# A change to a kernel

A Trainium2 kernel in raw Bass for eight cores. Each change is traced through the code before it is run; then its result is given, and at the end why.

## The inputs

From the reference program:

~~~python
kernel_name = 'mk_seq_postln_d1_jaxref_1024_b21275'
def setup_inputs(seed: int = 0):
    np.random.seed(seed)
    _w = jnp.asarray
    def _L0_attn_setup():
        import jax, jax.numpy as jnp
        import numpy as np
        B, S, D, K = (4, 4096, 1024, 64)
        key = jax.random.key(seed)
        kx, kq, kk, kv, ko = jax.random.split(key, 5)
        scale = 1.0 / np.sqrt(D)
        return {'x': jax.random.normal(kx, (B, S, D), dtype=jnp.float32), 'Wq': jax.random.uniform(kq, (K, D), dtype=jnp.float32, minval=-scale, maxval=scale), 'Wk': jax.random.uniform(kk, (K, D), dtype=jnp.float32, minval=-scale, maxval=scale), 'Wv': jax.random.uniform(kv, (K, D), dtype=jnp.float32, minval=-scale, maxval=scale), 'Wo': jax.random.uniform(ko, (D, K), dtype=jnp.float32, minval=-1.0 / np.sqrt(K), maxval=1.0 / np.sqrt(K))}
    _L0_attn_in = _L0_attn_setup()
    def _L0_ffn_setup():
        import jax, jax.numpy as jnp
        import numpy as np
        B, S, H, E, K, F = (4, 2048, 1024, 8, 512, 4096)
        key = jax.random.key(seed)
        k0, k1, k2, k3 = jax.random.split(key, 4)
        sc = lambda d: 1.0 / np.sqrt(d).astype(np.float32)
        return {'x': jax.random.normal(k0, (B, S, H), jnp.float32), 'Wg': jax.random.normal(k1, (E, H), jnp.float32) * sc(H), 'W1': jax.random.normal(k2, (E, H, F), jnp.float32) * sc(H), 'b1': jnp.zeros((E, F), jnp.float32), 'W2': jax.random.normal(k3, (E, F, H), jnp.float32) * sc(F), 'b2': jnp.zeros((E, H), jnp.float32)}
    _L0_ffn_in = _L0_ffn_setup()
    _d = {
        "L0_attn_x": _L0_attn_in["x"],
        "L0_attn_Wq": _L0_attn_in["Wq"],
        "L0_attn_Wk": _L0_attn_in["Wk"],
        "L0_attn_Wv": _L0_attn_in["Wv"],
        "L0_attn_Wo": _L0_attn_in["Wo"],
        "L0_ffn_Wg": _L0_ffn_in["Wg"],
        "L0_ffn_W1": _L0_ffn_in["W1"],
        "L0_ffn_b1": _L0_ffn_in["b1"],
        "L0_ffn_W2": _L0_ffn_in["W2"],
        "L0_ffn_b2": _L0_ffn_in["b2"],
    }
    _x0 = _d["L0_attn_x"]
    _d["L0_attn_x"] = jax.random.normal(jax.random.fold_in(jax.random.key(seed), 1), (8, 2048, 1024), dtype=_x0.dtype)
    del _x0
    return _d
~~~

## The kernel

This version passes the check below. Parts that the changes do not touch are left out, as marked.

~~~python
import numpy as np
import ml_dtypes
import concourse.bass as bass
import concourse.mybir as mybir
from concourse.bass_utils import run_bass_kernel_spmd
from contextlib import ExitStack
F32 = mybir.dt.float32
BF16 = mybir.dt.bfloat16
I32 = mybir.dt.int32
AF = mybir.ActivationFunctionType
ALU = mybir.AluOpType
IOA = bass.IndirectOffsetOnAxis
AX = mybir.AxisListType.X
S = 2048
D = 1024
HT = 8
E = 8
F = 4096
FT = 32
QD = 64
KSEL = 512
NCH = S // 128
NG = 4
NS = KSEL // 128
EPS = 1e-5
ROUNDS = 10
RING = 14
NPC = 16
T_FFN = FT + 2 * (3 + NS)
V_FFN = 2 * NS
S_ORDER = [[0, 1, 2, 3], [2, 3, 0, 1]]
AM_OFF = [0, 512, 896, 1152]
EARLY = 6
def piece_done(gi):
    e, k = divmod(gi, NPC)
    if k < 8:
        return e * T_FFN + 4 * (k + 1)
    hh, q = divmod(k - 8, 4)
    base = e * T_FFN + FT + hh * (3 + NS)
    return base + (q + 1 if q < 3 else 3 + NS)
def out_done(e, hh, i):
    return e * T_FFN + FT + hh * (3 + NS) + 3 + i + 1
def build_program():
    nc = bass.Bass("TRN2", target_bir_lowering=False)
    def din(name, shape, dt=F32):
        return nc.dram_tensor(name, shape, dt, kind="ExternalInput").ap()
# ... lines 47 to 59 left out
    out_d = nc.dram_tensor("out", [S, D], F32, kind="ExternalOutput").ap()
    x1acc = nc.dram_tensor("x1acc", [S, D], F32, kind="Internal").ap()
    x1bf = nc.dram_tensor("x1bf", [S, D], BF16, kind="Internal").ap()
    with ExitStack() as st_:
        def sb(name, shape, dt=F32):
            return st_.enter_context(nc.sbuf_tensor(name, shape, dt))
        def sem(name):
            return st_.enter_context(nc.semaphore(name))
# ... lines 68 to 71 left out
        outsb = sb("outsb", [128, NS, D], F32)
        pick_a = sb("pick_a", [128, NCH, 128], BF16)
        def h1T(k_):
            return big0[:, k_ * KSEL:(k_ + 1) * KSEL]
# ... lines 76 to 79 left out
        def two_slots(i):
            return ring[:, i:i + 2, :].rearrange("p s f -> p (s f)").bitcast(F32)
        xn = [outsb[:]] + [two_slots(i).rearrange("p (c d) -> p c d", d=D)
                           for i in (8, 10, 12)]
        x2 = ring[:, 0:8, :].rearrange("p s f -> p (s f)").bitcast(F32).rearrange(
# ... lines 85 to 114 left out
        kbias = sb("kbias", [1, 128], BF16)
        ones_b = sb("ones_b", [1, 128], BF16)
        deneps = sb("deneps", [128, NCH])
        rden = sb("rden", [128, NCH])
# ... lines 119 to 153 left out
        gsum = sb("gsum", [128, NS])
        G2 = [sb(f"G{i}", [128, NS]) for i in range(2)]
        idx2 = [sb(f"idx{i}", [128, NS], I32) for i in range(2)]
        b1f = sb("b1f", [128, E, FT])
        b2bf2 = [sb(f"b2bf{i}", [1, D], BF16) for i in range(2)]
        cb = sb("cb_s", [128, 1060], BF16)
        cf = sb("cf_s", [128, 138])
# ... lines 161 to 164 left out
        before = cb[:, 768:896]
# ... lines 166 to 169 left out
        C_EPS = cf[:, 136:137]
        C_NEG = cf[0:QD, 137:138]
# ... lines 172 to 176 left out
        bank = [st_.enter_context(nc.psum_tensor(f"bank{i}", [128, 512], F32))
# ... lines 178 to 182 left out
        ps_ex = [bank[5][:].bitcast(BF16), bank[6][:].bitcast(BF16)]
        PS4 = [bank[2], bank[3], bank[0], bank[1]]
        s_wkvq = sem("s_wkvq")
        s_xT = [sem(f"s_xT{g}") for g in range(NG)]
        s_xn = [sem(f"s_xn{g}") for g in range(NG)]
        s_cst = sem("s_cst")
        s_wsm = sem("s_wsm")
# ... lines 190 to 212 left out
        s_numb = sem("s_numb")
        s_st = sem("s_st")
        s_kvs = sem("s_kvs")
        s_gd = sem("s_gd")
        s_lgx = sem("s_lgx")
        s_del = sem("s_del")
        s_x1p = sem("s_x1p")
        s_sq = sem("s_sq")
        s_var = sem("s_var")
        s_ln = sem("s_ln")
        s_rstd = sem("s_rstd")
        s_nmr = sem("s_nmr")
        s_lgm = sem("s_lgm")
        s_esm = sem("s_esm")
        s_sm = sem("s_sm")
        s_norm = sem("s_norm")
        s_x1b = sem("s_x1b")
        s_x1st = sem("s_x1st")
        s_probT = sem("s_probT")
        s_cnt = sem("s_cnt")
        s_sum = sem("s_sum")
        s_tot = sem("s_tot")
        s_base = sem("s_base")
        s_slot = sem("s_slot")
        s_slotT = sem("s_slotT")
        s_pick = sem("s_pick")
        s_disp = sem("s_disp")
        s_idx = sem("s_idx")
        s_gat = sem("s_gat")
        s_ext = sem("s_ext")
        s_exe = sem("s_exe")
        s_wld = [sem(f"s_wld{i}") for i in range(RING)]
        s_b2p = [sem("s_b2a"), sem("s_b2b")]
        s_tffn = sem("s_tffn")
        s_vffn = sem("s_vffn")
        s_affn = sem("s_affn")
        s_gsc = sem("s_gsc")
        s_x2ld = [sem(f"s_x2ld{i}") for i in range(NCH)]
        s_var2 = sem("s_var2")
        s_ln2 = sem("s_ln2")
        s_rstd2 = sem("s_rstd2")
        s_shift2 = sem("s_shift2")
        s_norm2 = sem("s_norm2")
        s_ost = sem("s_ost")
        s_vself = sem("s_vself")
        block = st_.enter_context(nc.Block())
        @block.sync
        def _(sync):
            def load_xT(g):
                if g >= 2:
                    sync.wait_ge(s_gx, g - 1)
                sync.dma_start(out=xTf[g % 2].rearrange("p k t -> p (k t)"),
                               in_=xT_d[g]).then_inc(s_xT[g], 16)
            def load_xn(g):
                sync.dma_start(
                    out=xn[g],
                    in_=x_d[512 * g:512 * (g + 1), :].rearrange("(c p) d -> p c d", p=128),
                ).then_inc(s_xn[g], 16)
            sync.dma_start(out=wkvq_f, in_=wkvq_d).then_inc(s_wkvq, 16)
            load_xT(0)
            load_xT(1)
            load_xn(0)
            load_xT(2)
            load_xn(1)
            load_xT(3)
            load_xn(2)
            load_xn(3)
            for g in range(NG):
                sync.wait_ge(s_norm, 4 * (g + 1))
                sync.dma_start(
                    out=x1acc[512 * g:512 * (g + 1), :].rearrange("(c p) d -> p c d", p=128),
                    in_=xn[g]).then_inc(s_x1st, 16)
            sync.wait_ge(s_gsc, 16 * NS * E)
            for c in range(NCH):
                sync.dma_start(out=x2[:, c, :],
                               in_=x1acc[128 * c:128 * (c + 1), :]).then_inc(s_x2ld[c], 16)
            for c in range(NCH):
                sync.wait_ge(s_norm2, c + 1)
                sync.dma_start(out=out_d[128 * c:128 * (c + 1), :],
                               in_=x2[:, c, :]).then_inc(s_ost, 16)
            sync.wait_ge(s_ost, 16 * NCH)
        @block.gpsimd
        def _(gpsimd):
            def wload(gi):
                e, k = divmod(gi, NPC)
                if gi >= RING:
                    gpsimd.wait_ge(s_tffn, piece_done(gi - RING))
                src = w1_d[e, k] if k < 8 else w2_d[e, (k - 8) // 4, (k - 8) % 4]
                gpsimd.dma_start(out=ring[:, gi % RING, :],
                                 in_=src).then_inc(s_wld[gi % RING], 16)
            def gathers(e):
                gpsimd.wait_ge(s_idx, e + 1)
                if e > 0:
                    gpsimd.wait_ge(s_ext, NS * e)
                for sN in range(NS):
                    gpsimd.indirect_dma_start(
                        exg[:, sN, :], None,
                        x1bf, IOA(idx2[e % 2][:, sN:sN + 1], 0),
                    ).then_inc(s_gat, 16)
            def b2load(e):
                if e >= 2:
                    gpsimd.wait_ge(s_tffn, out_done(e - 2, 1, NS - 1))
                gpsimd.dma_start(out=b2bf2[e % 2][:],
                                 in_=b2_d[e:e + 1, :]).then_inc(s_b2p[e % 2], 16)
            def scatter_adds(e):
                if e > 0:
                    gpsimd.wait_ge(s_gsc, 16 * NS * e)
                gpsimd.wait_ge(s_vffn, e * V_FFN + V_FFN)
                for sN in range(NS):
                    gpsimd.indirect_dma_start(
                        x1acc, IOA(idx2[e % 2][:, sN:sN + 1], 0),
                        outsb[:, sN, :], None,
                        compute_op=ALU.add,
                    ).then_inc(s_gsc, 16)
            gpsimd.wait_ge(s_woT, 16)
            gpsimd.tensor_copy(woT_b, woT_f).then_inc(s_woTb, 1)
            b2load(0)
            b2load(1)
            for g in range(NG):
                gpsimd.wait_ge(s_nmr, g + 1)
                for c in range(4 * g, 4 * g + 4):
                    gpsimd.tensor_scalar(xn[g][:, c % 4, :], xn[g][:, c % 4, :],
                                         rstd1[:, c:c + 1], nmr1[:, c:c + 1],
                                         ALU.mult, ALU.add).then_inc(s_norm, 1)
                gpsimd.wait_ge(s_norm, 4 * (g + 1))
                gpsimd.dma_start(
                    out=x1bf[512 * g:512 * (g + 1), :].rearrange("(c p) d -> p c d", p=128),
                    in_=xn[g]).then_inc(s_x1b, 16)
                if g == 1:
                    gpsimd.wait_ge(s_xn[3], 16)
                if g >= 1:
                    wload(2 * g - 2)
                    wload(2 * g - 1)
            gpsimd.wait_ge(s_x1b, 16 * NG)
            gathers(0)
            wload(6)
            wload(7)
            gpsimd.wait_ge(s_x1st, 16 * NG)
            for gi in range(8, RING):
                wload(gi)
            for gi in range(RING, E * NPC):
                e, k = divmod(gi - RING, NPC)
                wload(gi)
                if k == 0 and e > 0:
                    scatter_adds(e - 1)
                if k == 3 and e + 1 < E:
                    gathers(e + 1)
                if k == 12 and e + 2 < E:
                    b2load(e + 2)
            scatter_adds(E - 1)
        @block.tensor
        def _(tensor):
            def t_kvq(g):
                xb = xTb[g % 2]
                tensor.wait_ge(s_xTb, g + 1)
                if g > 0:
                    tensor.wait_ge(s_feat, 2 * g - 1)
                    tensor.wait_ge(s_vb, g)
                tensor.matmul(bank[0][:], kbias[:], one_row[:], start=True, stop=False)
                for kt in range(HT):
                    mm = tensor.matmul(bank[0][:], wkvq_b[:, kt, 0:128], xb[:, kt, :],
                                       start=False, stop=(kt == HT - 1))
                mm.then_inc(s_kv, 1)
                if g > 0:
                    tensor.wait_ge(s_feat, 2 * g)
                tensor.matmul(bank[1][0:QD, :], ones_b[0:1, 0:QD], one_row[:],
                              start=True, stop=False)
                for kt in range(HT):
                    mm = tensor.matmul(bank[1][0:QD, :], wkvq_b[:, kt, 128:192], xb[:, kt, :],
                                       start=False, stop=(kt == HT - 1))
                mm.then_inc(s_q, 1)
            def t_gate(g):
                if g > 0:
                    tensor.wait_ge(s_part, g)
                for kt in range(HT):
                    r = 32 * (kt % 4)
                    mm = tensor.matmul(bank[2][r:r + 32, :], wg_c[:, kt, :],
                                       xTf[g % 2][:, kt, :],
                                       start=(kt < 4), stop=(kt >= 4))
                mm.then_inc(s_gx, 1)
            tensor.wait_ge(s_init, 1)
            tensor.wait_ge(s_wb, 1)
            t_kvq(0)
            tensor.wait_ge(s_wgs, 1)
            tensor.matmul(bank[7][:, 0:32], mean_w, wg_s[:],
                          start=True, stop=True).then_inc(s_wgm, 1)
            tensor.wait_ge(s_wgc, 1)
            for kt in range(HT):
                mm = tensor.matmul(bank[7][0:QD, 64:72], woN_f[:, kt, :], wg_c[:, kt, 0:E],
                                   start=(kt == 0), stop=(kt == HT - 1))
            mm.then_inc(s_gw, 1)
            t_gate(0)
            for g in range(NG):
                tensor.wait_ge(s_feat, 2 * g + 2)
                tensor.wait_ge(s_vb, g + 1)
                if g > 0:
                    tensor.wait_ge(s_lgx, g)
                else:
                    tensor.wait_ge(s_gwe, 1)
                    tensor.wait_ge(s_cst, 48)
                for c in range(4):
                    mm = tensor.transpose(kvt_ps[:, 128 * c:128 * (c + 1)],
                                          KVb[:, 128 * c:128 * (c + 1)], identb)
                mm.then_inc(s_kvt, 1)
                if g > 0:
                    tensor.wait_ge(s_x1p, 4 * g - 1)
                for j in range(4):
# ... lines 420 to 422 left out
                    tensor.matmul(bank[3 + j % 2][:, 0:n], KVb[0:QD, 128 * j:128 * (j + 1)],
                                  Qb[g % 2][:, 128 * j:512],
                                  start=True, stop=True).then_inc(s_am, 1)
                if g + 1 < NG:
                    t_kvq(g + 1)
                    t_gate(g + 1)
                if g > 0:
                    tensor.wait_ge(s_x1p, 4 * g)
                    tensor.wait_ge(s_kvs, g)
                    tensor.matmul(bank[5][0:QD + 1, :], kv_b[:], Qb[g % 2],
                                  start=True, stop=False)
                tensor.wait_ge(s_kvts, g + 1)
                tensor.wait_ge(s_amb, 4 * g + 4)
                for j in range(4):
                    n = 128 * (4 - j)
                    mm = tensor.matmul(bank[5][0:QD + 1, 128 * j:512], kvt[:, j, 64:129],
                                       amb[:, AM_OFF[j]:AM_OFF[j] + n],
                                       start=(g == 0 and j == 0), stop=(j == 3))
                mm.then_inc(s_num, 1)
                for c in range(4):
                    mm = tensor.matmul(bank[7][0:QD, 0:QD + 1], kvt[:, c, 0:QD],
                                       kvt[:, c, 64:129], start=(c == 0), stop=(c == 3))
                mm.then_inc(s_st, 1)
                tensor.wait_ge(s_kvs, g + 1)
                tensor.wait_ge(s_numf, g + 1)
                tensor.wait_ge(s_part, g + 1)
                for c in range(4):
                    tensor.matmul(gd_ps[:, c, :], num_f[:, 128 * c:128 * (c + 1)], gw_e[:],
                                  start=True, stop=True)
                    mm = tensor.matmul(xg_ps[:, c, :], part[g % 2][:, 128 * c:128 * (c + 1)],
                                       sel32, start=True, stop=True)
                mm.then_inc(s_gd, 1)
                tensor.wait_ge(s_numb, g + 1)
                if g == 0:
                    tensor.wait_ge(s_woTb, 1)
                for c in range(4):
                    if c >= 2:
                        tensor.wait_ge(s_x1p, 4 * g + c - 1)
                    b = 3 if c % 2 == 0 else 5
                    tensor.matmul(bank[b][:], num_b[:, 128 * c:128 * (c + 1)],
                                  woT_b[:, 0:512], start=True, stop=True)
                    tensor.matmul(bank[b + 1][:], num_b[:, 128 * c:128 * (c + 1)],
                                  woT_b[:, 512:1024], start=True, stop=True).then_inc(s_del, 1)
            tensor.wait_ge(s_sm, NG)
            tensor.transpose(bank[2][:, 0:128], sm_sb[:].rearrange("p c e -> p (c e)"),
                             identf).then_inc(s_probT, 1)
            for r in range(ROUNDS):
                tensor.wait_ge(s_cnt, r + 1)
                tensor.matmul(bank[3][:, 0:8], same, cnt[:],
                              start=True, stop=True).then_inc(s_sum, 1)
            tensor.wait_ge(s_tot, 1)
            tensor.matmul(bank[3][:, 0:2], before, tot[:], start=True, stop=True)
            tensor.matmul(bank[3][:, 2:4], same, tot[:],
                          start=True, stop=True).then_inc(s_base, 1)
            tensor.wait_ge(s_slot, 1)
            tensor.transpose(bank[2][:, 0:128], slot_t, identf).then_inc(s_slotT, 1)
            def t_dispatch(e):
                tensor.wait_ge(s_pick, e + 1)
                for c in range(NCH):
                    mm = tensor.matmul(ps_gd, pick_a[:, c, :],
                                       pay[:, c, :, :].rearrange("p s v -> p (s v)"),
                                       start=(c == 0), stop=(c == NCH - 1))
                mm.then_inc(s_disp, 1)
            def t_exT(e, sN):
                if sN == 0:
                    tensor.wait_ge(s_gat, 16 * NS * (e + 1))
                if NS * e + sN >= 2:
                    tensor.wait_ge(s_exe, NS * e + sN - 1)
                for kt in range(HT):
                    mm = tensor.transpose(ps_ex[sN % 2][:, 128 * kt:128 * (kt + 1)],
                                          exg[:, sN, 128 * kt:128 * (kt + 1)], identb)
                mm.then_inc(s_ext, 1)
            t_dispatch(0)
            for sN in range(NS):
                t_exT(0, sN)
            for e in range(E):
                AB = e * FT
                VB = e * V_FFN
                tensor.wait_ge(s_exe, NS * (e + 1))
                for g8 in range(8):
                    if g8 == 2 and e + 1 < E:
                        t_dispatch(e + 1)
                    gi = e * NPC + g8
                    tensor.wait_ge(s_wld[gi % RING], 16 * (gi // RING + 1))
                    for jj in range(4):
                        kk = g8 * 4 + jj
                        if AB + kk - 1 > 0:
                            tensor.wait_ge(s_affn, AB + kk - 1)
                        if kk < 2 and e > 0:
                            tensor.wait_ge(s_vffn, VB - 4 + kk + 1)
                        for kt in range(HT):
                            mm = tensor.matmul(bank[kk % 2][:],
                                               slot[gi % RING][:, kt, 128 * jj:128 * (jj + 1)],
                                               exT2[e % 2][:, kt * KSEL:(kt + 1) * KSEL],
                                               start=(kt == 0), stop=(kt == HT - 1))
                        mm.then_inc(s_tffn, 1)
                tensor.wait_ge(s_b2p[e % 2], 16 * (e // 2 + 1))
                if e > 0:
                    tensor.wait_ge(s_vffn, VB)
                for hh in range(2):
                    for q in range(4):
                        gi = e * NPC + 8 + 4 * hh + q
                        tensor.wait_ge(s_wld[gi % RING], 16 * (gi // RING + 1))
                        if hh == 0:
                            tensor.wait_ge(s_affn, AB + 8 * (q + 1))
                        for i in range(NS):
                            sN = S_ORDER[hh][i] if q == 3 else i
                            if hh == 0 and q == 0 and sN == 2:
                                tensor.wait_ge(s_affn, AB + FT)
                            if hh == 1 and q == 0:
                                tensor.wait_ge(s_vffn, VB + sN + 1)
                            for f in range(8):
                                mm = tensor.matmul(PS4[sN][:],
                                                   h1T(8 * q + f)[:, 128 * sN:128 * (sN + 1)],
                                                   slot[gi % RING][:, f, :],
                                                   start=(q == 0 and f == 0), stop=False)
                            if q == 3:
                                mm = tensor.matmul(PS4[sN][:], ones_b[:],
                                                   b2bf2[e % 2][0:1, 512 * hh:512 * (hh + 1)],
                                                   start=False, stop=True)
                                mm.then_inc(s_tffn, 1)
                        if q < 3:
                            mm.then_inc(s_tffn, 1)
                        if hh == 1 and e + 1 < E:
                            t_exT(e + 1, q)
        @block.vector
        def _(vector):
            vcnt = [0]
            def vg(ins):
                ins.then_inc(s_vself, 1)
                vcnt[0] += 1
                vector.wait_ge(s_vself, vcnt[0])
            def cast_xT(g):
                vector.wait_ge(s_xT[g], 16)
                if g >= 2:
                    vector.wait_ge(s_q, g - 1)
                vector.tensor_copy(xTb[g % 2], xTf[g % 2]).then_inc(s_xTb, 1)
            def feats(g):
                vector.wait_ge(s_exp, 2 * g + 1)
                if g > 0:
                    vector.wait_ge(s_am, 4 * g)
                vector.scalar_tensor_tensor(KVb[0:QD, :], exp_k, 1.0, bank[0][0:QD, :],
                                            ALU.min, ALU.max).then_inc(s_feat, 1)
                vector.wait_ge(s_exp, 2 * g + 2)
                vector.scalar_tensor_tensor(Qb[g % 2], exp_q, 1.0, bank[1][0:QD, :],
                                            ALU.min, ALU.max).then_inc(s_feat, 1)
            def stats_a(g):
                cs = slice(4 * g, 4 * g + 4)
                vg(vector.tensor_tensor(mean1[:, cs], sums[:, cs, 0], sums[:, cs, 1], ALU.add))
                vg(vector.tensor_scalar_mul(mean1[:, cs], mean1[:, cs], 1.0 / D))
                vg(vector.tensor_tensor(msq1[:, cs], mean1[:, cs], mean1[:, cs], ALU.mult))
                vector.wait_ge(s_sq, 4 * g + 4)
                vector.scalar_tensor_tensor(var1[:, cs], ssq[:, cs], 1.0 / D, msq1[:, cs],
                                            ALU.mult, ALU.subtract).then_inc(s_var, 1)
            def stats_b(g):
                cs = slice(4 * g, 4 * g + 4)
                vector.wait_ge(s_rstd, g + 1)
                vector.scalar_tensor_tensor(nmr1[:, cs], mean1[:, cs], -1.0, rstd1[:, cs],
                                            ALU.mult, ALU.mult).then_inc(s_nmr, 1)
                vg(vector.tensor_tensor(
                    lg[:, cs, :], lgx[:, cs, :],
                    rstd1[:, cs].unsqueeze(2).broadcast_to((128, 4, E)), ALU.mult))
                vg(vector.reduce_max(lmax[:, cs].unsqueeze(2), lg[:, cs, :], AX))
                vector.tensor_tensor(
# ... lines 587 to 589 left out
            def stats_c(g):
                cs = slice(4 * g, 4 * g + 4)
                vector.wait_ge(s_esm, g + 1)
                vg(vector.reduce_sum(esum[:, cs].unsqueeze(2), e_sb[:, cs, :], AX))
                vg(vector.reciprocal(erec[:, cs], esum[:, cs]))
                vector.tensor_tensor(
                    sm_sb[:, cs, :], e_sb[:, cs, :],
                    erec[:, cs].unsqueeze(2).broadcast_to((128, 4, E)),
                    ALU.mult).then_inc(s_sm, 1)
            vector.memset(one_row[:], 1.0)
            vector.memset(ones_b[:], 1.0)
            vector.memset(kbias[:, 0:QD], 1.0)
            vector.memset(kbias[:, QD:128], 0.0)
# ... lines 603 to 625 left out
            vector.wait_ge(s_cst, 48)
            for g in range(NG):
                cs = slice(4 * g, 4 * g + 4)
                for j in range(4):
                    n = 128 * (4 - j)
                    vector.wait_ge(s_am, 4 * g + j + 1)
                    vector.tensor_tensor(amb[:, AM_OFF[j]:AM_OFF[j] + n],
                                         bank[3 + j % 2][:, 0:n], cmask[:, 0:n],
                                         ALU.mult).then_inc(s_amb, 1)
                if g > 0:
                    stats_b(g - 1)
                if g + 1 < NG:
                    feats(g + 1)
                vector.wait_ge(s_numf, g + 1)
                vector.tensor_copy(num_b, num_f[0:QD, :]).then_inc(s_numb, 1)
                vector.wait_ge(s_st, g + 1)
                vg(vector.tensor_tensor(state_f[:], state_f[:], bank[7][0:QD, 0:QD + 1],
                                        ALU.add))
                vector.tensor_copy(kv_b[:], state_f[:]).then_inc(s_kvs, 1)
                vector.wait_ge(s_gd, g + 1)
                vg(vector.tensor_scalar_add(deneps[:, cs].unsqueeze(2), gd_ps[:, :, 8:9], 1e-6))
                vg(vector.reciprocal(rden[:, cs], deneps[:, cs]))
                vg(vector.tensor_tensor(
                    gdr[:, cs, :], gd_ps[:, :, 0:E],
                    rden[:, cs].unsqueeze(2).broadcast_to((128, 4, E)), ALU.mult))
                vector.tensor_tensor(lgx[:, cs, :], gdr[:, cs, :], xg_ps,
                                     ALU.add).then_inc(s_lgx, 1)
                vector.wait_ge(s_xn[g], 16)
                for c in range(4):
                    cc = 4 * g + c
                    b = 3 if c % 2 == 0 else 5
                    vector.wait_ge(s_del, cc + 1)
                    vector.scalar_tensor_tensor(
                        xn[g][:, c, 0:512], bank[b][:], rden[:, cc:cc + 1],
                        xn[g][:, c, 0:512], ALU.mult, ALU.add,
                        accum_out=sums[:, cc, 0:1])
                    vector.scalar_tensor_tensor(
                        xn[g][:, c, 512:1024], bank[b + 1][:], rden[:, cc:cc + 1],
                        xn[g][:, c, 512:1024], ALU.mult, ALU.add,
                        accum_out=sums[:, cc, 1:2]).then_inc(s_x1p, 1)
                if g + 2 < NG:
                    cast_xT(g + 2)
                if g > 0:
                    stats_c(g - 1)
                vector.wait_ge(s_x1p, 4 * g + 4)
                stats_a(g)
            stats_b(NG - 1)
            stats_c(NG - 1)
            vector.wait_ge(s_sm, NG)
            vg(vector.tensor_copy(gsplit[:, :, :, 0], sm_sb[:]))
            vg(vector.tensor_tensor(gres, sm_sb[:], gsplit[:, :, :, 0], ALU.subtract))
            vector.wait_ge(s_probT, 1)
            vg(vector.tensor_copy(prob, bank[2][:, 0:128]))
            for r in range(ROUNDS):
                vg(vector.tensor_tensor(cand[:], thr[:].bitcast(I32).broadcast_to((128, 8)),
                                        step_s[:, r, :], ALU.bitwise_or))
                with nc.allow_low_precision(reason="counts up to 128 are exact in bf16"):
                    for k in range(1, 8):
                        ins = vector.tensor_scalar(ge[:, k - 1, :], prob,
                                                   cand[:, k:k + 1].bitcast(F32), None,
                                                   ALU.is_ge, ALU.add,
                                                   accum_out=cnt[:, k:k + 1])
                ins.then_inc(s_cnt, 1)
                vector.wait_ge(s_sum, r + 1)
                vg(vector.scalar_tensor_tensor(kept[:], bank[3][:, 0:8], float(KSEL),
                                               cand[:].bitcast(F32),
                                               ALU.is_ge, ALU.mult))
                vg(vector.reduce_max(thr[:], kept[:], AX))
            with nc.allow_low_precision(reason="counts up to 128 are exact in bf16"):
                vector.tensor_scalar(gt, prob, thr[:], None, ALU.is_gt, ALU.add,
                                     accum_out=tot[:, 0:1])
                vector.tensor_scalar(eq, prob, thr[:], None, ALU.is_equal, ALU.add,
                                     accum_out=tot[:, 1:2]).then_inc(s_tot, 1)
            vector.wait_ge(s_tot, 1)
            vector.tensor_tensor_scan(gt_run, gt, zero[:], 0.0, ALU.add, ALU.add)
            vg(vector.tensor_tensor_scan(eq_run, eq, zero[:], 0.0, ALU.add, ALU.add))
            vector.wait_ge(s_base, 1)
            vg(vector.tensor_copy(base[:], bank[3][:, 0:4]))
            vector.tensor_scalar_add(base[:, 0:1], base[:, 0:1], -4097.0)
            vg(vector.scalar_tensor_tensor(base[:, 1:2], base[:, 1:2], -4097.0,
                                           base[:, 2:3], ALU.add, ALU.add))
            vector.scalar_tensor_tensor(gt, gt_run, base[:, 0:1], gt,
                                        ALU.add, ALU.mult)
            vg(vector.scalar_tensor_tensor(eq, eq_run, base[:, 1:2], eq,
                                           ALU.add, ALU.mult))
            vector.scalar_tensor_tensor(slot_t, gt, 4096.0, eq,
                                        ALU.add, ALU.add).then_inc(s_slot, 1)
            vg(vector.tensor_copy(gsplit[:, :, :, 1], gres))
            vg(vector.tensor_tensor(gsplit[:, :, :, 2], gres, gsplit[:, :, :, 1],
# ... lines 715 to 723 left out
            def picks(e):
                if e > 0:
                    vector.wait_ge(s_disp, e)
                vector.tensor_tensor(
                    pick_a[:],
                    slot_a[:, :, e].unsqueeze(2).broadcast_to((128, NCH, 128)),
                    iota_s[:, 0:128].unsqueeze(1).broadcast_to((128, NCH, 128)),
                    ALU.is_equal)
                vg(vector.tensor_tensor(
                    pick_b[:],
                    slot_b[:, :, e].unsqueeze(2).broadcast_to((128, NCH, NS)),
                    iota_s[:, 128:128 + NS].unsqueeze(1).broadcast_to((128, NCH, NS)),
                    ALU.is_equal))
                vector.tensor_tensor(
                    pay[:, :, :, 0:2],
                    pick_b[:].unsqueeze(3).broadcast_to((128, NCH, NS, 2)),
                    ids_sb.unsqueeze(2).broadcast_to((128, NCH, NS, 2)),
                    ALU.mult)
                vector.tensor_tensor(
                    pay[:, :, :, 2:5],
                    pick_b[:].unsqueeze(3).broadcast_to((128, NCH, NS, 3)),
                    gsplit[:, :, e, :].unsqueeze(2).broadcast_to((128, NCH, NS, 3)),
                    ALU.mult).then_inc(s_pick, 1)
            def slots_of(e):
                if e >= 2:
                    vector.wait_ge(s_gsc, 16 * NS * (e - 1))
                vector.wait_ge(s_disp, e + 1)
                vg(vector.tensor_copy(dg[:].rearrange("p s v -> p (s v)"), ps_gd))
                vector.scalar_tensor_tensor(idx2[e % 2][:], dg[:, :, 1], 128.0,
                                            dg[:, :, 0], ALU.mult,
                                            ALU.add).then_inc(s_idx, 1)
                vg(vector.tensor_tensor(gsum[:], dg[:, :, 2], dg[:, :, 3], ALU.add))
                vg(vector.tensor_tensor(G2[e % 2][:], gsum[:], dg[:, :, 4], ALU.add))
            picks(0)
            slots_of(0)
            for e in range(E):
                if e + 1 < E:
                    picks(e + 1)
                    slots_of(e + 1)
                for hh in range(2):
                    for i in range(NS):
                        sN = S_ORDER[hh][i]
                        if hh == 0 and i == 0 and e > 0:
                            vector.wait_ge(s_gsc, 16 * NS * e)
                        vector.wait_ge(s_tffn, out_done(e, hh, i))
                        vector.tensor_scalar(outsb[:, sN, 512 * hh:512 * (hh + 1)],
                                             PS4[sN][:], G2[e % 2][:, sN:sN + 1],
                                             None, ALU.mult).then_inc(s_vffn, 1)
            def stats2(c):
                vector.wait_ge(s_x2ld[c], 16)
                vector.bn_stats(half_st[:, c, 0:6], x2[:, c, 0:512])
                vg(vector.bn_stats(half_st[:, c, 6:12], x2[:, c, 512:1024]))
                vector.bn_aggr(mv[:, c, :], half_st[:, c, :]).then_inc(s_var2, 1)
            stats2(0)
            for c in range(NCH):
                if c + 1 < NCH:
                    stats2(c + 1)
                vector.wait_ge(s_rstd2, c + 1)
                vector.scalar_tensor_tensor(shift2[:, c:c + 1], mv[:, c, 0:1], -1.0,
                                            rstd2[:, c:c + 1], ALU.mult,
                                            ALU.mult).then_inc(s_shift2, 1)
        @block.scalar
        def _(scalar):
            scalar.dma_start(out=wg_f.rearrange("p k e -> p (k e)"),
                             in_=wg_d).then_inc(s_wsm, 16)
            scalar.dma_start(out=cf[:], in_=cf_d).then_inc(s_cst, 16)
            scalar.dma_start(out=woN_f.rearrange("p k m -> p (k m)"),
                             in_=woN_d).then_inc(s_wsm, 16)
            scalar.dma_start(out=cb[:], in_=cb_d).then_inc(s_cst, 16)
            scalar.dma_start(out=woT_f, in_=woT_d).then_inc(s_woT, 16)
            scalar.dma_start(out=step_s[:].rearrange("p r k -> p (r k)"),
                             in_=step_d).then_inc(s_cst, 16)
            scalar.dma_start(out=b1f[:].rearrange("p e f -> p (e f)"),
                             in_=b1_d).then_inc(s_wsm, 16)
            def exps(g):
                scalar.wait_ge(s_kv, g + 1)
                if g > 0:
                    scalar.wait_ge(s_feat, 2 * g)
                scalar.activation(exp_k, bank[0][0:QD, :], AF.Exp,
                                  bias=C_NEG).then_inc(s_exp, 1)
                if g > 0:
# ... lines 805 to 810 left out
            def parts(g):
                scalar.wait_ge(s_gx, g + 1)
                if g >= 2:
                    scalar.wait_ge(s_gd, g - 1)
                scalar.activation(part[g % 2], bank[2][:], AF.Copy).then_inc(s_part, 1)
            def e_soft(g):
                cs = slice(4 * g, 4 * g + 4)
                scalar.wait_ge(s_lgm, g + 1)
                scalar.activation(e_sb[:, cs, :], lg[:, cs, :], AF.Exp).then_inc(s_esm, 1)
            scalar.wait_ge(s_cst, 48)
            exps(0)
            parts(0)
            for g in range(NG):
                cs = slice(4 * g, 4 * g + 4)
                scalar.wait_ge(s_kvt, g + 1)
                if g > 0:
                    scalar.wait_ge(s_st, g)
                scalar.activation(kvt[:, :, 0:128],
                                  kvt_ps.rearrange("p (c m) -> p c m", c=4),
                                  AF.Copy).then_inc(s_kvts, 1)
                if g + 1 < NG:
                    exps(g + 1)
                scalar.wait_ge(s_num, g + 1)
                scalar.activation(num_f, bank[5][0:QD + 1, :], AF.Copy).then_inc(s_numf, 1)
                if g + 1 < NG:
                    parts(g + 1)
                if g > 0:
# ... lines 838 to 849 left out
                scalar.activation(rstd1[:, cs], ln1[:, cs], AF.Exp,
                                  scale=-0.5).then_inc(s_rstd, 1)
            e_soft(NG - 1)
            def a_exT(e):
                for sN in range(NS):
                    scalar.wait_ge(s_ext, NS * e + sN + 1)
                    scalar.activation(
                        exT2[e % 2][:].rearrange("p (k s) -> p k s", k=HT)[
                            :, :, 128 * sN:128 * (sN + 1)],
                        ps_ex[sN % 2].rearrange("p (k s) -> p k s", k=HT),
                        AF.Copy).then_inc(s_exe, 1)
            a_exT(0)
            scalar.wait_ge(s_wsm, 48)
            for e in range(E):
                for kk in range(FT):
                    scalar.wait_ge(s_tffn, e * T_FFN + kk + 1)
                    scalar.activation(h1T(kk), bank[kk % 2][:], AF.Gelu_apprx_tanh,
                                      bias=b1f[:, e, kk:kk + 1]).then_inc(s_affn, 1)
                if e + 1 < E:
                    a_exT(e + 1)
            def rstd_of(c):
                scalar.wait_ge(s_var2, c + 1)
                scalar.activation(lnv[:, c:c + 1], mv[:, c, 1:2], AF.Ln,
                                  bias=C_EPS).then_inc(s_ln2, 1)
                scalar.wait_ge(s_ln2, c + 1)
                scalar.activation(rstd2[:, c:c + 1], lnv[:, c:c + 1], AF.Exp,
                                  scale=-0.5).then_inc(s_rstd2, 1)
# ... lines 877 to 885 left out
def _consts():
    i = np.arange(128)
    bf = ml_dtypes.bfloat16
    triu = (i[:, None] <= i[None, :]).astype(np.float32)
    cmask = np.concatenate([triu, np.ones((128, 384), np.float32)], axis=1)
    same = i[:, None] % E == i[None, :] % E
    before = same & (i[:, None] // E < i[None, :] // E)
    t = i[:, None] + 128 * np.arange(NCH)[None, :]
    ids = np.stack([t % 128, t // 128], axis=-1).reshape(128, NCH * 2)
    iota = np.tile(np.concatenate([i, np.arange(NS)])[None, :], (128, 1))
    cb = np.concatenate([np.eye(128), cmask, same, before, ids, iota], axis=1).astype(bf)
    sel32 = (i[:, None] % 32 == np.arange(E)[None, :]).astype(np.float32)
    cf = np.concatenate([np.eye(128), sel32, np.full((128, 1), EPS), np.full((128, 1), -1.0)],
                        axis=1).astype(np.float32)
    step = np.arange(8)[None, :] << (27 - 3 * np.arange(ROUNDS))[:, None]
    step = np.tile(step.reshape(1, 8 * ROUNDS), (128, 1)).astype(np.int32)
    return dict(cb=cb, cf=cf, step=step)
def _rows_by_tile(w):
    n, m = w.shape
    return np.ascontiguousarray(
        w.reshape(n // 128, 128, m).transpose(1, 0, 2)).reshape(128, -1)
def _w1_tiles(w1):
    w = np.asarray(w1).reshape(E, 8, 128, 8, 512)
    return np.ascontiguousarray(w.transpose(0, 3, 2, 1, 4)).reshape(E, 8, 128, 4096)
def _w2_tiles(w2):
    w = np.asarray(w2).reshape(E, 4, 8, 128, 2, 512)
    return np.ascontiguousarray(w.transpose(0, 4, 1, 3, 2, 5)).reshape(E, 2, 4, 128, 4096)
def kernel(L0_attn_x, L0_attn_Wq, L0_attn_Wk, L0_attn_Wv, L0_attn_Wo,
           L0_ffn_Wg, L0_ffn_W1, L0_ffn_b1, L0_ffn_W2, L0_ffn_b2):
    x = np.asarray(L0_attn_x)
    B = x.shape[0]
# ... lines 917 to 940 left out
~~~

## The check

Each version is built for the chip and then run in the instruction-level simulator with its race detector on. The run must end, and the outputs must be finite and agree with the reference within bounds. A version can fail by a data race, a semaphore race, a deadlock, NaN or inf, wrong values, a read of memory that it has not written, or a refusal by the build. The simulator fills memory that was never written with NaN and refuses most reads of bytes that still belong to an earlier tile.

## Change 1, to the kernel above

~~~diff
--- before.py
+++ after.py
@@ -243,6 +243,8 @@
         s_exe = sem("s_exe")
         s_wld = [sem(f"s_wld{i}") for i in range(RING)]
         s_b2p = [sem("s_b2a"), sem("s_b2b")]
+        s_b2m = sem("s_b2m")
+        s_b2v = sem("s_b2v")
         s_tffn = sem("s_tffn")
         s_vffn = sem("s_vffn")
         s_affn = sem("s_affn")
@@ -311,7 +313,7 @@
                     ).then_inc(s_gat, 16)
             def b2load(e):
                 if e >= 2:
-                    gpsimd.wait_ge(s_tffn, out_done(e - 2, 1, NS - 1))
+                    gpsimd.wait_ge(s_b2m, 2 * (e - 1))
                 gpsimd.dma_start(out=b2bf2[e % 2][:],
                                  in_=b2_d[e:e + 1, :]).then_inc(s_b2p[e % 2], 16)
             def scatter_adds(e):
@@ -492,6 +494,14 @@
                     mm = tensor.transpose(ps_ex[sN % 2][:, 128 * kt:128 * (kt + 1)],
                                           exg[:, sN, 128 * kt:128 * (kt + 1)], identb)
                 mm.then_inc(s_ext, 1)
+            def t_b2(e, hh):
+                tensor.wait_ge(s_b2p[e % 2], 16 * (e // 2 + 1))
+                if hh == 0:
+                    tensor.wait_ge(s_idx, min(e + 2, E))
+                else:
+                    tensor.wait_ge(s_b2v, 2 * e + 1)
+                tensor.matmul(bank[4][:], ones_b[:], b2bf2[e % 2][0:1, 512 * hh:512 * (hh + 1)],
+                              start=True, stop=True).then_inc(s_b2m, 1)
             t_dispatch(0)
             for sN in range(NS):
                 t_exT(0, sN)
@@ -502,6 +512,8 @@
                 for g8 in range(8):
                     if g8 == 2 and e + 1 < E:
                         t_dispatch(e + 1)
+                    if g8 == 4 or g8 == 6:
+                        t_b2(e, g8 // 2 - 2)
                     gi = e * NPC + g8
                     tensor.wait_ge(s_wld[gi % RING], 16 * (gi // RING + 1))
                     for jj in range(4):
@@ -516,7 +528,6 @@
                                                exT2[e % 2][:, kt * KSEL:(kt + 1) * KSEL],
                                                start=(kt == 0), stop=(kt == HT - 1))
                         mm.then_inc(s_tffn, 1)
-                tensor.wait_ge(s_b2p[e % 2], 16 * (e // 2 + 1))
                 if e > 0:
                     tensor.wait_ge(s_vffn, VB)
                 for hh in range(2):
@@ -535,16 +546,16 @@
                                 mm = tensor.matmul(PS4[sN][:],
                                                    h1T(8 * q + f)[:, 128 * sN:128 * (sN + 1)],
                                                    slot[gi % RING][:, f, :],
-                                                   start=(q == 0 and f == 0), stop=False)
+                                                   start=(q == 0 and f == 0),
+                                                   stop=(q == 3 and f == 7))
                             if q == 3:
-                                mm = tensor.matmul(PS4[sN][:], ones_b[:],
-                                                   b2bf2[e % 2][0:1, 512 * hh:512 * (hh + 1)],
-                                                   start=False, stop=True)
                                 mm.then_inc(s_tffn, 1)
                         if q < 3:
                             mm.then_inc(s_tffn, 1)
-                        if hh == 1 and e + 1 < E:
-                            t_exT(e + 1, q)
+                        if e + 1 < E and hh == 0 and q == 3:
+                            t_exT(e + 1, 0)
+                        if e + 1 < E and hh == 1 and q < 3:
+                            t_exT(e + 1, q + 1)
         @block.vector
         def _(vector):
             vcnt = [0]
@@ -760,15 +771,24 @@
                 if e + 1 < E:
                     picks(e + 1)
                     slots_of(e + 1)
+                if e > 0:
+                    vector.wait_ge(s_gsc, 16 * NS * e)
                 for hh in range(2):
+                    vector.wait_ge(s_b2m, 2 * e + hh + 1)
+                    for sN in range(NS):
+                        ins = vector.tensor_scalar(outsb[:, sN, 512 * hh:512 * (hh + 1)],
+                                                   bank[4][:], G2[e % 2][:, sN:sN + 1],
+                                                   None, ALU.mult)
+                    ins.then_inc(s_b2v, 1)
+                for hh in range(2):
+                    vector.wait_ge(s_b2v, 2 * e + hh + 1)
                     for i in range(NS):
                         sN = S_ORDER[hh][i]
-                        if hh == 0 and i == 0 and e > 0:
-                            vector.wait_ge(s_gsc, 16 * NS * e)
+                        hs = slice(512 * hh, 512 * (hh + 1))
                         vector.wait_ge(s_tffn, out_done(e, hh, i))
-                        vector.tensor_scalar(outsb[:, sN, 512 * hh:512 * (hh + 1)],
-                                             PS4[sN][:], G2[e % 2][:, sN:sN + 1],
-                                             None, ALU.mult).then_inc(s_vffn, 1)
+                        vector.scalar_tensor_tensor(outsb[:, sN, hs], PS4[sN][:],
+                                                    G2[e % 2][:, sN:sN + 1], outsb[:, sN, hs],
+                                                    ALU.mult, ALU.add).then_inc(s_vffn, 1)
             def stats2(c):
                 vector.wait_ge(s_x2ld[c], 16)
                 vector.bn_stats(half_st[:, c, 0:6], x2[:, c, 0:512])
~~~

### Trace

1. The hunks, in order.
   - Two semaphores, `s_b2m` and `s_b2v`, are added.
   - `b2load(e)`, for e>=2, now waits on `s_b2m >= 2*(e-1)` instead of `s_tffn`.
   - `t_b2(e, hh)` is new. It is a K=1 matmul of `ones_b` with half of `b2bf2[e % 2]` into `bank[4]`, incrementing `s_b2m`.
   - `t_b2` is called at g8 4 and 6. The `s_b2p` wait moves into it.
   - The W2 group in `PS4` loses its bias matmul, and `stop` moves to q=3, f=7.
   - `t_exT(e+1, ·)` moves one piece earlier, to hh=0 q=3 and hh=1 q=0..2.
   - Vector moves the `s_gsc` wait up, writes `outsb` from `bank[4]` times `G2`, increments `s_b2v`, then adds `PS4*G2` with `scalar_tensor_tensor`.

2. `s_b2m` arithmetic. Expert e contributes counts 2e+1 and 2e+2. `b2load(2)` waits for 2, which is both matmuls of expert 0, the previous readers of `b2bf2[0]`. `b2load(7)` waits for 12, which is expert 5 done. The reads are covered. `s_b2p[e % 2]` for e=2 needs 32, the second load on that semaphore, and e=7 needs 64. The counts match.

3. `s_tffn` arithmetic. Each hh gives 3 increments for q<3 and NS at q=3, now on the f=7 matmul. T_FFN = 32+14 = 46 still holds, so `piece_done` and `out_done` remain right. The accumulation starts at q=0, f=0 on each bank and ends at q=3, f=7. Values: G2*b2 + G2*PS4 equals G2*(PS4+b2) apart from rounding.

4. Does `bank[4]` collide with another user? The definition of `ps_gd` is left out, so both placements are tried.
   - If `ps_gd` is in bank 4: `t_dispatch(e+1)` runs at g8=2, and `t_b2(e,0)` at g8=4 waits for `s_idx >= e+2`, which follows the `ps_gd` copy through `vg`. For e=7 the minimum gives 8, already met.
   - `t_b2(e,1)` waits for `s_b2v >= 2e+1`, put on the last of four reads; the Trainium skill's PSUM page states that VectorE's queue is strict FIFO.
   - The next expert's `t_dispatch` and `t_b2` follow `s_vffn >= VB-4+1` at kk=0. That increment comes after Vector's own wait for both `s_b2v` counts.
   - If `ps_gd` is elsewhere, bank 4's earlier printed users are the phase-one attention matmuls, whose readers finished before `s_sm`.

   No bank conflict is seen on the printed lines.

5. Can the new waits form a cycle? Take e=1. `t_b2(1,0)` needs `s_idx >= 3`, and `slots_of(2)` waits for `s_gsc >= 64`, which is `scatter_adds(0)`. Gpsimd issues that after `wload(30)`, which waits for `piece_done(16)` = 46+4 = 50, the end of g8=0 of expert 1. Before it in the queue, `b2load(2)` needs `s_b2m >= 2`, met in expert 0. `scatter_adds(0)` needs `s_vffn >= 8`, and expert 0's additions depend only on expert 0. So Tensor, blocked at g8=4, is past everything the chain needs. Expert 0: `slots_of(1)` has no `s_gsc` wait. Expert 7: `scatter_adds(6)` follows `wload(126)`, waiting for 7*46+4, also before g8=4. There is no cycle.

6. The moved transposes. `t_exT(e+1,0)` waits for `s_gat >= 16*4*(e+2)`. `gathers(e+1)` follows `wload(16e+17)`, which needs the fourth piece of expert e, long done. `t_exT(e+1,2)` needs `s_exe >= 4(e+1)+1`; `a_exT(e+1)` follows the 32 GELUs of e, already needed by q=3. `exT2[(e+1)%2]` was last read by expert e-1, earlier on Tensor. Closed.

7. Operands. `scalar_tensor_tensor` takes one PSUM tensor, one SBUF tensor and a [128,1] scalar, within the PSUM page's one-PSUM-input rule. The read of `outsb` follows `s_b2v >= 2e+hh+1`, a real completion wait on the same engine's write.

8. The write into `outsb` now happens earlier. Who used those bytes before? `xn = [outsb[:]] + ...`, so `outsb` is `xn[0]`. Two DMAs read it: gpsimd's `x1bf` store (`s_x1b`) and sync's `x1acc` store, `in_=xn[g]).then_inc(s_x1st, 16)`. For e>0 the `s_gsc` wait protects the buffer. For e=0, `if e > 0` skips it.

9. Is the `x1bf` store ordered for e=0? `gpsimd.wait_ge(s_x1b, 16 * NG)` precedes `gathers(0)`; `t_exT(0,0)` waits for `s_gat`, and `t_b2(0,0)` follows on Tensor. That side is closed.

10. Is the `x1acc` store ordered for e=0? The only printed wait on `s_x1st` is `gpsimd.wait_ge(s_x1st, 16 * NG)`, placed after `wload(6)` and `wload(7)` and before wloads 8 to 13. Before the change, the first `outsb` write waited for `out_done(0,0,0)` = 36. That needs pieces 8 to 11, loaded after the `s_x1st` wait, so the order came through the weight loads.

11. Now the first write waits for `s_b2m >= 1`. Its chain:
    - Tensor at g8=4 of expert 0 has consumed pieces 0 to 3. Pieces 0 to 5 are issued inside the g loop, ahead of the `s_x1st` wait.
    - `s_b2p[0]` comes from `b2load(0)`, issued near the beginning of gpsimd's stream.
    - `s_idx >= 2` comes from `slots_of(1)`, which depends on `s_disp` and `s_pick`.
    - `s_exe >= 4` leads back to `gathers(0)`, also ahead of the `s_x1st` wait; `s_affn` leads to Scalar's GELUs.

    None passes through `s_x1st`. The hh=1 write waits for `s_b2m >= 2` at g8=6, after pieces 0 to 5, which are also ahead of it. Sync itself signals nothing else after these stores.

12. Could another relation order it? The store is issued once `s_norm >= 4`, but its completion is only known through `s_x1st`. The DMA page says the ordering available is the completion semaphore. The left-out Vector lines 715 to 723 could not be examined. In time the store of group 0 is issued far ahead of the expert phase, so the bytes would most likely be read before they are overwritten. What is missing is the ordering, not the likely value.

13. Weighing. Counts, bank use, deadlock and operands close. What remains is the expert-0 `tensor_scalar` into `outsb` against sync's read of `xn[0]` for `x1acc`, with the moved write no longer behind pieces 8 to 11. The detector should report a write unordered with a DMA read in SBUF. The doubt is whether it flags a pair that is far apart in simulated time. The forecast is a data race.

Verdict before the run: it fails with a data race (chance of passing: 24 in 100).

### Result

The version failed with a data race.

~~~text
RaceCondition: Single-core race (core 0)
WRITE(outsb) without proper synchronization with prior op READ(outsb) that updates s_x1st to 16, but this WRITE only waited on s_x1st >= 0. The prior op is SDMA packets on HWDGE queue of SP (qSPDynamicHW) engines 0,1,2,3,4,5,6,7,8,9,10,11,12,13,14,15 (#9 on engine 0).
Prior Instruction I-58 :  SP DMACopy out=[dt.float32@x1acc_set:[[1024, 128], [131072, 4], [1, 1024]]] in=[dt.float32@outsb_set:[[4096, 128], [1024, 4], [1, 1024]]] queue=qSPDynamicHW mode=Copy oob_is_err=True cce_op=AluOpType.bypass single_packet=False ant_dge_precooked=True  update:S[s_x1st]+=16
Current Instruction I-6465 : DVE TensorScalarPtr out=[dt.float32@outsb_set:[[4096, 128], [1, 512]]] in=[dt.float32@bank4_set:[[512, 128], [1, 512]], dt.float32@G0_set:[[4, 128], [1, 1]]] op0=AluOpType.mult reverse0=False op1=AluOpType.bypass reverse1=False apply_transpose=False is_tensor_scalar_addr=False is_scalar_tensor_tensor=False is_tensor_tensor_scan=False negate_second_output=False 
~~~

## Trying a fix

Steps 10 and 11 found it: I-58 is sync's `x1acc` store reading `outsb` as `xn[0]`, raising `s_x1st` to 16; I-6465 is expert 0's `bank[4]` write, which waited for 0. Vector must wait for all 64, because the four stores share the count.

~~~diff
--- before.py
+++ after.py
@@ -774,4 +774,6 @@
                 if e > 0:
                     vector.wait_ge(s_gsc, 16 * NS * e)
+                else:
+                    vector.wait_ge(s_x1st, 16 * NG)
                 for hh in range(2):
                     vector.wait_ge(s_b2m, 2 * e + hh + 1)
~~~

The wait puts every `x1acc` store before the first write into `outsb`. The stores need only `s_norm`, finished long before expert 0, and 64 is the last count of `s_x1st`, so neither a cycle nor a late increment arises. Experts above 0 keep their `s_gsc` wait, and the `x1bf` read is ordered through the gathers. The remaining risk is a second fault hidden behind this one, perhaps in `bank[4]`, since the placement of `ps_gd` is not printed. Chance of passing: 88 in 100.

The patched version passed the check.

The pass confirms that 64 on `s_x1st` orders the store before expert 0's first `outsb` write, with no deadlock; the patched version was not run on a chip. It cures the fault. "The stores need only `s_norm`" is too narrow: sync also passes `sync.wait_ge(s_gx, g - 1)` for g=2 and 3 before them.

## Why change 1 failed

The Trainium skill's DMA page makes the full completion count the ordering that a kernel has. Before the change, `out_done(0, 0, 0)` = 36 carried it, through piece 8, which gpsimd loads after `gpsimd.wait_ge(s_x1st, 16 * NG)`. So the missing order is real on a chip too, but the store is issued long before the write; damage there is not run and unclear.

The trace in hindsight. Steps 8 to 11 decided it: the alias, the skipped e=0 wait, and the order formerly carried by the weight loads.

Step 11 is false in "Sync itself signals nothing else after these stores": sync later increments `s_x2ld[c]` and `s_ost`. Those follow `s_gsc` 512, so they order nothing here.

Step 12 left Vector's omitted lines open. The message settles that, since the write had waited on `s_x1st >= 0`. It also settles step 13's doubt whether a pair far apart in time is flagged. Step 4 tried both placements of the unprinted `ps_gd`; the patched version's pass agrees with the closed bank and deadlock steps in the simulator.

To carry over. When a change moves the first write of an aliased buffer earlier, list the accesses to the buffer under its other name, DMA reads among them, and follow whether the new chain still contains a wait for their completion, which may have come only through an unrelated load.
